# A change to a kernel

A Trainium2 kernel in raw Bass. Each change is traced through the code before it is run; then its result is given, and at the end why.

## The inputs

From the reference program:

~~~python
kernel_name = 'mk_xattn_ffn_d1_seqx_r8_c3f5f6'
~~~

The reference program's inputs, by name, type and shape:

~~~text
x: float32 [4, 512, 128]
ctx_1024: float32 [4, 77, 128]
mask_BxS2_bf0: bool [4, 77]
L0_xattn_Wq: float32 [128, 128]
L0_xattn_bq: float32 [128]
L0_xattn_Wk: float32 [128, 128]
L0_xattn_bk: float32 [128]
L0_xattn_Wv: float32 [128, 128]
L0_xattn_bv: float32 [128]
L0_xattn_Wo: float32 [128, 128]
L0_xattn_bo: float32 [128]
L0_ffn_w_r1: float32 [128, 32]
L0_ffn_b_r1: float32 [32]
L0_ffn_w_r2: float32 [32, 8]
L0_ffn_b_r2: float32 [8]
L0_ffn_w_h1: float32 [128, 32]
L0_ffn_b_h1: float32 [32]
L0_ffn_w_h2: float32 [32, 1]
L0_ffn_b_h2: float32 [1]
L0_ffn_expert_w1: float32 [8, 256, 64]
L0_ffn_expert_b1: float32 [8, 64]
L0_ffn_expert_w2: float32 [8, 64, 384]
L0_ffn_expert_b2: float32 [8, 384]
L0_ffn_w_s1: float32 [256, 64]
L0_ffn_b_s1: float32 [64]
L0_ffn_w_s2: float32 [64, 384]
L0_ffn_b_s2: float32 [384]
L0_ffn_shared_weight: float32 []
L0_ffn_w_f1: float32 [128, 256]
L0_ffn_b_f1: float32 [256]
L0_ffn_w_f2: float32 [256, 128]
L0_ffn_b_f2: float32 [128]
L0_ffn_integration_weight: float32 [128]
L0_ffn_mu: float32 [128]
~~~

## The kernel

This version passes the check below. Parts that the changes do not touch are left out, as marked.

~~~python
from contextlib import ExitStack
import numpy as np
import concourse.bass as bass
from concourse import mybir
F32 = mybir.dt.float32
F32R = mybir.dt.float32r
BF16 = mybir.dt.bfloat16
U32 = mybir.dt.uint32
U8 = mybir.dt.uint8
ACT = mybir.ActivationFunctionType
ALU = mybir.AluOpType
AX_X = mybir.AxisListType.X
P = 128
B, S, D = 4, 512, 128
KL = 77
NH, DH = 16, 8
NG = 4
NS = 4
ROWS = 32
ONE_ROW = 3 * DH
NT = S // P
E, H = 8, 64
NK = E * H // P
NB = B
ONE_UNIT = H
LAST = 2 * NB - 1
NEG = -float(2 ** 100)
EPS = 1e-5
DT = 0.1
EXP_LN, GELU_TANH = 6, 10
G_BANKS = 3
MASK_ROUNDED = (3, 5, 7, 8)
POOL_CLEARS = 9
KEYS_CLEARED = 5
# ... lines 35 to 49 left out
PLACES = {
# ... lines 51 to 53 left out
    "S": ((-16.04, None, -15.64, None), 0.75), "mT": ((-3.14, -2.18, None, None), 0),
    "sc": ((-1.83, None, None, None), 1), "exp": ((None, 0, None, None), 1), "pv": ((1.57, None, None, None), 1),
    "ev": ((None, 15.7, 16.99, None), 0), "norm": ((None, None, 17.18, None), 0),
    "o": ((19.11, None, 20.07, None), 0), "o2r": ((None, 20.0, None, None), 0), "o2x": ((None, None, 22.19, None), 0),
    "x2T": ((24.03, 25.17, None, None), 0), "r1": ((25.21, 26.09, None, None), 0),
    "lg": ((27.34, None, 27.87, None), 0), "lge": ((None, 29.66, None, None), 0),
    "lgx": ((None, None, 29.75, 33.39), 0), "bc": ((34.03, 34.63, 35.42, None), 1.21),
}
SETUP = {
    "selmax": ((None, None, -12.24, None), 0), "clear": ((None, None, -61.93, None), 0),
    "vecs": ((-4.61, -1.21, None, None), 0), "prep": ((None, None, -40.09, None), 0),
    "cols": ((-35.68, -33.14, None, None), 0), "ctxT": ((-41.13, -34.9, None, None), 0),
    "kput": ((None, -30.295, None, None), 0.01), "kproj": ((-34.86, -30.31, -30.84, None), 0.01),
    "vproj": ((-17.39, None, -16.97, None), 0), "setup2": ((None, 0.78, 1.31, None), 0),
    "w2split": ((None, None, None, -3.1), 0), "w1split": ((None, None, None, 8.32), 0),
}
FIRST_FFN = {
# ... lines 71 to 75 left out
STEP = 24
FFN_PLACES = {
# ... lines 78 to 88 left out
TAIL = (("h1", "f1a", "f1b"), ("h2", "f2"))
LAST_FFN = {
    ("known", 7, 0): (None, None, None, 192.22), ("sp", 7, 2): (None, 183.61, None, None),
    ("gt", 7, 2): (None, 195.38, None, None), ("mix", 7, 2): (None, None, 194.55, None),
    ("fin", 6, 0): (198.24, None, 194.99, None),
}
ENGINES = ("pe", "act", "dve", "pool")
STAGE_COUNT = {"q": NG, "S": NG * NT, "sc": NH, "exp": NH, "pv": NH, "bc": 4, "kproj": NG, "kput": NG}
def engine_order(engine):
    e = ENGINES.index(engine)
    placed = []
    for table, batches in ((PLACES, B), (SETUP, 1)):
        for stage, (at, pitch) in table.items():
            if at[e] is not None:
                placed += [(at[e] + NH * b + pitch * k, (stage, b, k)) for b in range(batches) for k in range(STAGE_COUNT.get(stage, 1))]
    placed += [(at[e], key) for key, at in FIRST_FFN.items() if at[e] is not None]
    placed.sort(key=lambda item: item[0])
    order = [key for at, key in placed]
    placed = [(STEP * s + at[e], (stage, s, k)) for (stage, k), at in FFN_PLACES.items() if at[e] is not None for s in range(2 * NB)]
    placed += [(at[e], ("known", LAST, 0)) for key, at in LAST_FFN.items() if key[0] == "known" and at[e] is not None]
    placed = [(LAST_FFN[key][e] if key in LAST_FFN else at, key) for at, key in placed]
    placed = [(at, key) for at, key in placed if key not in order and (key[0] != "fin" or key[1] >= NB)]
    placed.sort(key=lambda item: item[0])
    return order + [key for at, key in placed]
def act_steps(stage, i, k):
    if stage == "tail":
        return len(TAIL[k]) * len(parts(i))
    if stage in ("gt", "halves"):
        return 1 if i < NB else 3 if (stage, i, k) == ("gt", LAST, 2) else 2
    return {"ln1r": 2, "cols": 3, "vecs": 2, "ctxT": 1, "kput": 2, "kproj": 1, "setup2": 1, "xT": 1, "q": 1, "mT": 1, "exp": 1, "ev": 1, "o2r": 2,
            "x2T": 1, "r1": 1, "lge": 1, "bc": 1, "w1": NK + 1, "sp": 3}.get(stage, 0)
def dve_steps(stage, i, k):
    if stage == "mix":
        return (4, 3, 8)[k] if i < NB else (5, 4, 10 if i < LAST else 11)[k]
    if stage == "fin":
        return len(parts(i))
    if stage == "tail":
        return 2 * len(parts(i))
    if stage == "bc":
        return k % 2
    return {"ln1": 9, "ln1x": 8, "clear": 13, "prep": 10, "selmax": 1, "kproj": 3, "vproj": NG, "setup2": 10, "q": 1, "S": 1, "ev": 1, "norm": 2,
            "o": 10, "o2x": 8, "lg": 11, "lgx": 4, "round": 1, "mask": 2 * NK}.get(stage, 0)
def pool_steps(stage, i, k):
    if stage == "halves":
        return 1 if i < NB else 2
    return {"xbo": 1, "w1split": 2, "lgx": 4, "w2split": 2, "low": NK if k < 2 else 1, "add": 2, "known": 2}.get(stage, 0)
def max_read(s, k):
    return 1
def parts(s):
    return [slice(0, S)] if s < 2 * NB - 1 else [slice(0, S // 2), slice(S // 2, S)]
class Done:
    def __init__(self, order, steps, total=0):
        self.before, self.steps = {}, steps
        for stage in order:
            self.before[stage] = total
            total += steps(*stage)
    def __call__(self, stage, b, k=0, i=None):
        return self.before[(stage, b, k)] + (self.steps(stage, b, k) if i is None else i)
def bank_jobs(order):
    jobs, used, turn = {}, [0] * G_BANKS, 0
    for stage, b, k in order:
# ... lines 150 to 155 left out
        elif stage in ("cols", "vecs", "ctxT", "kproj", "vproj", "xT", "q", "mT", "S", "o", "x2T", "r1", "lg", "bc"):
# ... lines 157 to 165 left out
def xattn_moe_kernel(nc, x, ctx, mask, Wq, bq, Wk, bk, Wv, bv, Wo, bo, w_r1, b_r1, w_r2, b_r2, w_h1, b_h1,
# ... lines 167 to 170 left out
    act_at, dve_at = Done(order["act"], act_steps), Done(order["dve"], dve_steps)
    pool_at = Done(order["pool"], pool_steps, POOL_CLEARS + 1)
    with ExitStack() as stack:
        def sb(name, shape, dt=F32):
            return stack.enter_context(nc.sbuf_tensor(name, shape, dt))
        def sem(name):
            return stack.enter_context(nc.semaphore(name))
# ... lines 178 to 180 left out
        ones = sb("ones", [P, P])
# ... lines 182 to 186 left out
        rs = sb("rs", [P, 2, 5, NT])
        xn = sb("xn", [P, 2, NT, D])
        xnT = sb("xnT", [P, 2, S])
        taken = sb("taken", [P, 2, S], F32R)
        qs = sb("qs", [P, 2, NG, S], F32R)
        KB = sb("KB", [P, B, NG, NS, KL], F32R)
        VB = sb("VB", [P, B, NS, NG, ROWS])
        OB = sb("OB", [P, NG, ROWS])
        ctx_tok = sb("ctx_tok", [P, B, D])
        ctxT = sb("ctxT", [P, B * KL])
        bv_row = sb("bv_row", [KL, D])
        mask_words = sb("mask_words", [1, B * KL // 4], U32)
        mask_row = sb("mask_row", [1, B * KL])
        sel_mask = sb("sel_mask", [1, NS, ROWS])
        qk_rows = sb("qk_rows", [2 * NG, NS, DH])
        qk_arr = sb("qk_arr", [2 * NG, NS, ROWS])
        qk_cols = sb("qk_cols", [P, 2, NG])
        qk_taken = sb("qk_taken", [P, 2, NG])
        W_att = sb("W_att", [P, 4, D])
        Wq_sb, Wk_sb, Wv_sb, Wo_sb = (W_att[:, i, :] for i in range(4))
        WqA = sb("WqA", [P, NG, NS, ROWS])
        WkA = sb("WkA", [P, NG, NS, ROWS])
        sel_max = sb("sel_max", [P, NH, KL], F32R)
        m_tok = sb("m_tok", [P, 2, NT, P])
        mT = sb("mT", [P, 2, S], F32R)
        PT = sb("PT", [P, 3, S])
        rden = sb("rden", [P, S])
        oT = sb("oT", [P, 2, S])
        w_r1_sb = sb("w_r1_sb", [P, D // 4])
        w_r2_sb = sb("w_r2_sb", [D // 4, E])
        br2_row = sb("br2_row", [P, E])
        hr = sb("hr", [D // 4, S])
# ... lines 219 to 225 left out
        vec_rows = sb("vec_rows", [V_END, P])
        cols = sb("cols", [P, V_END])
# ... lines 228 to 235 left out
        b2_s = sb("b2_s", [P, 3 * D], BF16)
        wf1_sb = sb("wf1_sb", [P, 2 * D])
        wf2_sb = sb("wf2_sb", [P, 2, D])
        wh1_sb = sb("wh1_sb", [P, P])
        wh2_col = sb("wh2_col", [P, 1])
        wh2_sb = sb("wh2_sb", [P, P])
        xT = sb("xT", [P, NB, S])
        Wb = sb("Wb", [P, 2, NB, S])
        Ib = sb("Ib", [P, 2, NB, S], BF16)
        OH = sb("OH", [P, 2, NB, S], BF16)
        hid = sb("hid", [P, NK + 1, S])
        w2_in = hid[:].rearrange("p j s -> p (j s)")[:, 0:(NK + 1) * 3 * D].rearrange("p (j o) -> p j o", o=3 * D)
# ... lines 248 to 250 left out
        b2_rep = staged[0:3 * E, 3 * S:3 * S + 3 * D]
        shared_hi = sb("shared_hi", [P, S], F32R)
        keys_split = Wb[:].rearrange("p u b s -> p (u b s)")[:, 0:2 * B * KL].rearrange("p (i b k) -> p i b k", i=2, b=B)
        mask_hi = qs[:].rearrange("p u g s -> p (u g) s")
        mask_lo = KB[:].rearrange("p b g j k -> p (b g j k)")[:, 0:2 * NK * S].rearrange("p (u s) -> p u s", s=S)
        shared_lo = taken[:, 0, :]
        vT = VB[:].rearrange("p b j g r -> p b (j g r)")
        flat = [t[:].rearrange("p u t d -> p u (t d)") for t in (xn, m_tok)]
        st_b, st_g = [flat[0][:, 0, :], xnT[:, 1, :]], [flat[1][:, u, :] for u in range(2)]
        st_a = [t[:].rearrange("p g j r -> p (g j r)") for t in (WqA, WkA)]
        acc_g, acc_a = oT[:, 0, :], xnT[:, 0, :]
        nerr, tmp = ctx_tok[:].rearrange("p b d -> p (b d)"), W_att[:].rearrange("p w d -> p (w d)")
        x_hi, x_lo = (sel_max[:].rearrange("p h k -> p (h k)")[:, i * S:(i + 1) * S] for i in range(2))
        v_hi, v_lo = taken[:, 1, :], mT[:, 0, :]
        xnext, hh = oT[:, 1, :], flat[0][:, 1, :]
        fh = diag_w[:].rearrange("p u t d -> p u (t d)")
        th, rf, zf = rden, PT[:, 0, :], PT[:, 1, :]
        bank = [stack.enter_context(nc.psum_tensor(f"bank{i}", [P, 512], F32)) for i in range(8)]
        G = bank[0:3]
        ST = bank[3:6]
        NUM, DEN = bank[6], bank[7]
        CT = [[bank[3], bank[4], bank[5]], [bank[6], bank[7], bank[2]]]
        const_in, vec_in, attw_in, ctx_in, proj_in, ffnw_in = (
            sem(n) for n in ("const_in", "vec_in", "attw_in", "ctx_in", "proj_in", "ffnw_in"))
        x_in = [sem(f"x_in{b}") for b in range(B)]
        out_done = sem("out_done")
        act_done, dve_done, pool_done = sem("act_done"), sem("dve_done"), sem("pool_done")
        bank_full = [sem(f"bank_full{i}") for i in range(G_BANKS)]
        scores_full, pv_done, stream_full = sem("scores_full"), sem("pv_done"), sem("stream_full")
        block = stack.enter_context(nc.Block())
        N_VEC, N_ATT, N_CTX, N_PROJ, N_FFN = 9, 5, 1, 5, 19
        def chunks(s):
            return 2 if s < NB else 3
        def chunk_order(s, k):
            return [0, 2, 1] if (s, k) == (LAST, 2) else [0, 1, 2][:chunks(s)] if k < 2 else [1, 2, 0] if s >= NB else [1, 0]
        def chunk_no(s, k, q):
            if k == 2 and q < chunks(s):
                q = chunk_order(s, k).index(q)
            return sum(3 * chunks(i) for i in range(s)) + k * chunks(s) + q
# ... lines 290 to 303 left out
        before = {}
# ... lines 305 to 309 left out
        def await_product(eng, key):
            i, n = jobs[key]
            eng.wait_ge(bank_full[i], n + 1)
            return G[i]
        @block.sync
        def _(sp):
            def load(dst, src, signal):
                with nc.allow_non_contiguous_dma(reason="small parameters"):
                    sp.dma_start(dst, src).then_inc(signal, 16)
            def row(v):
                return v.rearrange("(a n) -> a n", a=1)
# ... lines 321 to 324 left out
            load(Wq_sb, Wq, attw_in)
            load(qk_rows[0:NG], bq.rearrange("(j g d) -> g j d", j=NS, g=NG), attw_in)
            load(qk_rows[NG:2 * NG], bk.rearrange("(j g d) -> g j d", j=NS, g=NG), attw_in)
            load(mask_words[:], row(mask), attw_in)
            load(Wv_sb, Wv, proj_in)
            load(bv_row[:], bv.partition_broadcast(KL), proj_in)
            load(Wo_sb, Wo, proj_in)
            load(bo_row[:], bo.partition_broadcast(P), proj_in)
            load(br2_row[:], b_r2.partition_broadcast(P), proj_in)
            load(x_tok[:, 1], x[1].rearrange("(t p) d -> p t d", p=P), x_in[1])
            sp.wait_ge(pool_done, 4)
            load(vec_rows[V_B1:V_B1 + 4, :], e_b1.rearrange("(k e) h -> k (e h)", e=2), vec_in)
            load(vec_rows[V_BS1:V_BS1 + 1, 0:H], row(b_s1), vec_in)
# ... lines 338 to 362 left out
            for b in range(B):
                cut = parts(NB + b)
                for h, part in enumerate(cut):
                    sp.wait_ge(dve_done, dve_at("fin", NB + b, 0, h + 1))
                    tiles = slice(part.start // P, part.stop // P)
                    sp.dma_start(out[b].rearrange("(t p) d -> p t d", p=P)[:, tiles], x_tok[:, b, tiles]).then_inc(out_done, 16)
            sp.wait_ge(out_done, 16 * sum(len(parts(NB + b)) for b in range(B)))
        @block.gpsimd
        def _(pool):
            n = [0]
            def step(ins):
                ins.then_inc(pool_done, 1)
                n[0] += 1
                if n[0] > 1:
                    pool.wait_ge(pool_done, n[0] - 1)
            def clears():
                tiles = [vec_rows[:], w2_in[:, NK], wh1_sb[:], wh2_col[:], KB[:].bitcast(F32), VB[:], m_tok[:], PT[:], b2_s[:]]
                assert len(tiles) == POOL_CLEARS
                for t in tiles:
                    step(pool.memset(t, 0.0))
                pool.wait_ge(const_in, 16)
                step(pool.tensor_copy(ident_bf[:], ident))
            clears()
            for stage, b, k in order["pool"]:
                if stage == "w1split":
                    pool.wait_ge(ffnw_in, 16 * N_FFN)
                    step(pool.tensor_copy(w1_hi[:], w1_in))
                    pool.wait_ge(pool_done, n[0])
                    step(pool.tensor_tensor(w1_lo[:], w1_in, w1_hi[:].bitcast(F32), ALU.subtract))
                elif stage == "halves":
# ... lines 393 to 396 left out
                elif stage == "w2split":
                    pool.wait_ge(ffnw_in, 16 * N_FFN)
                    step(pool.tensor_copy(w2_hi[:], w2_in))
                    pool.wait_ge(pool_done, n[0])
                    step(pool.tensor_tensor(w2_lo[:], w2_in, w2_hi[:].bitcast(F32), ALU.subtract))
                elif stage == "low" and k < 2:
                    if b == 0:
                        pool.wait_ge(scores_full, B * NH)
                    else:
                        pool.wait_ge(stream_full, chunk_no(b - 1, k + 1, chunks(b - 1)))
# ... lines 407 to 414 left out
                elif stage == "known":
                    pool.wait_ge(pool_done, n[0])
                    step(pool.tensor_tensor(acc_g, acc_g, nerr, ALU.mult))
                    step(pool.tensor_tensor(acc_a, acc_a, vT[:, b % NB, :], ALU.mult))
                elif stage == "add":
                    u = (3 * b + k) % 2
                    pool.wait_ge(dve_done, dve_at("mix", b, k))
                    step(pool.tensor_tensor(acc_a, acc_a, st_b[u] if b < NB else st_a[u], ALU.add))
                    step(pool.tensor_tensor(acc_g, acc_g, st_g[u] if b < NB else st_b[u], ALU.add))
                elif stage == "xbo":
                    pool.wait_ge(proj_in, 16 * N_PROJ)
                    pool.wait_ge(dve_done, dve_at("ln1x", b))
                    step(pool.tensor_tensor(x_tok[:, b], x_tok[:, b], bo_row[:].unsqueeze(1).to_broadcast([P, NT, D]), ALU.add))
                elif stage == "lgx":
                    pool.wait_ge(dve_done, dve_at("lgx", b))
                    if b > 0:
                        pool.wait_ge(act_done, act_at("bc", b - 1, 3))
                    eye = ident.unsqueeze(1).to_broadcast([P, NT, P])
                    for slot in range(2):
# ... lines 434 to 438 left out
        def _(pe):
            def open_bank(key):
                if key in before:
                    pe.wait_ge(*read_by(before[key]))
                return G[jobs[key][0]]
            def full(key, last):
                last.then_inc(bank_full[jobs[key][0]], 1)
            def ffn_stage(stage, s, k):
                c, second = s % NB, s >= NB
                if stage == "w1":
                    if s == 0:
                        pe.wait_ge(pool_done, pool_at("w1split", 0))
                    pe.wait_ge(pool_done, pool_at("halves", s))
                    for j in range(NK + 1):
                        t = open_bank((stage, s, j))
# ... lines 454 to 459 left out
                elif stage == "w2":
                    n = 3 * s + k
                    if n == 0:
                        pe.wait_ge(act_done, act_at("exp", B - 1, NH - 1))
                    if n == 1:
                        pe.wait_ge(act_done, act_at("ev", B - 1))
                        pe.wait_ge(dve_done, dve_at("ev", B - 1))
                    if n == 3 * NB + 1:
                        pe.wait_ge(*read_by(last_g2))
# ... lines 469 to 472 left out
                    if k == 0:
                        pe.wait_ge(pool_done, pool_at("low", s, 2))
                    else:
                        pe.wait_ge(dve_done, dve_at("mask", s, k - 1))
# ... lines 477 to 515 left out
            for stage, b, k in order["pe"]:
                if (stage, b, k) in jobs and stage in PLACES | SETUP:
                    t = open_bank((stage, b, k))
                if stage == "cols":
                    pe.wait_ge(dve_done, dve_at("prep", 0))
                    pe.wait_ge(const_in, 16)
                    full((stage, b, k), pe.transpose(t[:, 0:2 * NG], qk_arr[:].rearrange("p j r -> p (j r)"), ident[0:2 * NG, 0:2 * NG]))
                elif stage == "vecs":
                    pe.wait_ge(vec_in, 16 * N_VEC)
                    full((stage, b, k), pe.transpose(t[:, 0:V_END], vec_rows[:], ident[0:V_END, 0:V_END]))
                elif stage == "ctxT":
                    pe.wait_ge(const_in, 16)
                    pe.wait_ge(ctx_in, 16 * N_CTX)
                    for i in range(B):
                        last = pe.transpose(t[:, i * KL:(i + 1) * KL], ctx_tok[0:KL, i, :], ident[0:KL, 0:KL])
                    full((stage, b, k), last)
                elif stage == "kproj":
                    pe.wait_ge(act_done, act_at("ctxT", 0))
                    pe.wait_ge(dve_done, dve_at("prep", 0))
                    pe.matmul(t[:, 0:B * KL], lhsT=WkA[:, k], rhs=ctxT[:], start=True, stop=False)
                    full((stage, b, k), pe.matmul(t[:, 0:B * KL], lhsT=sel_mask[0:1], rhs=mask_row[0:1], start=False, stop=True))
                elif stage == "vproj":
                    pe.wait_ge(proj_in, 16 * N_PROJ)
                    for i in range(B):
                        last = pe.matmul(t[0:KL, i * D:(i + 1) * D], lhsT=ctxT[:, i * KL:(i + 1) * KL], rhs=Wv_sb, start=True, stop=True)
                    full((stage, b, k), last)
                elif stage == "xT":
                    pe.wait_ge(dve_done, dve_at("ln1x", b))
                    for i in range(NT):
                        last = pe.transpose(t[:, i * P:(i + 1) * P], xn[:, 0, i, :], ident)
                    full((stage, b, k), last)
                elif stage == "q":
                    pe.wait_ge(act_done, act_at("xT", b))
                    full((stage, b, k), pe.matmul(t[:], lhsT=WqA[:, k], rhs=xnT[:, b % 2, :], start=True, stop=True))
                elif stage == "S":
                    g, i = k // NT, k % NT
                    if b == 0 and k == 0:
                        pe.wait_ge(dve_done, dve_at("kproj", 0, NG - 1))
                        pe.wait_ge(act_done, act_at("kput", 0, NG - 1))
                    if i == 0:
                        pe.wait_ge(dve_done, dve_at("q", b, g))
# ... lines 557 to 563 left out
                elif stage == "sc":
                    g, j, n = k // NS, k % NS, b * NH + k
                    if k == 0:
                        pe.wait_ge(act_done, act_at("mT", b))
                        pe.wait_ge(dve_done, dve_at("selmax", 0))
                    if n >= 3:
                        pe.wait_ge(act_done, act_at("exp", (n - 3) // NH, (n - 3) % NH))
                    pe.matmul(ST[n % 3][0:KL, :], lhsT=KB[:, b, g, j, :], rhs=qs[:, b % 2, g, :], start=True, stop=False)
                    pe.matmul(ST[n % 3][0:KL, :], lhsT=sel_max[:, NG * j + g, :], rhs=mT[:, b % 2, :],
                              start=False, stop=True).then_inc(scores_full, 1)
                elif stage == "pv":
                    g, j, n = k // NS, k % NS, b * NH + k
                    if b == 0 and k == 0:
                        pe.wait_ge(dve_done, dve_at("vproj", 0))
                    if b > 0 and k == 0:
                        pe.wait_ge(act_done, act_at("ev", b - 1))
                        pe.wait_ge(dve_done, dve_at("ev", b - 1))
                    pe.wait_ge(act_done, act_at("exp", b, k))
                    pe.matmul(NUM[ROWS * j:ROWS * (j + 1), :], lhsT=VB[:, b, j, g, :], rhs=PT[:, n % 3, :],
                              start=(g == 0), stop=(g == NG - 1))
                    pe.matmul(DEN[ROWS * j:ROWS * (j + 1), :], lhsT=OB[:, g, :], rhs=PT[:, n % 3, :],
                              start=(g == 0), stop=(g == NG - 1)).then_inc(pv_done, 1)
                elif stage == "o":
                    pe.wait_ge(dve_done, dve_at("norm", b))
                    for i in range(NT):
                        last = pe.matmul(t[:, i * P:(i + 1) * P], lhsT=oT[:, b % 2, i * P:(i + 1) * P], rhs=Wo_sb, start=True, stop=True)
                    full((stage, b, k), last)
# ... lines 591 to 595 left out
                elif stage == "r1":
                    if b == 0:
                        pe.wait_ge(ffnw_in, 16 * N_FFN)
                    pe.wait_ge(act_done, act_at("x2T", b))
                    full((stage, b, k), pe.matmul(t[0:D // 4, :], lhsT=w_r1_sb[:], rhs=xT[:, b, :], start=True, stop=True))
# ... lines 601 to 605 left out
                elif stage == "bc":
                    pe.wait_ge(pool_done, pool_at("lgx", b, 0, k + 1))
                    if k % 2 == 0:
                        last = pe.matmul(t[:], lhsT=ones[:], rhs=diag_w[:, k // 2], start=True, stop=True)
# ... lines 610 to 615 left out
        def _(act):
            n = [0]
            def step(ins):
                ins.then_inc(act_done, 1)
                n[0] += 1
                if n[0] > 1:
                    act.wait_ge(act_done, n[0] - 1)
            def settle():
                act.wait_ge(act_done, n[0])
            def rstd(r):
                step(act.activation(rs[:, r, 0, :], rs[:, r, 3, :], ACT.Ln))
                settle()
                step(act.activation(rs[:, r, 1, :], rs[:, r, 0, :], ACT.Exp, scale=-0.5))
            loaded = [None]
            def functions(chosen):
                if loaded[0] != chosen:
                    act.add_instruction(mybir.InstLoadActFuncSet(name=nc.get_next_instruction_name(), act_func_set_id=chosen, ins=[], outs=[]))
                    loaded[0] = chosen
# ... lines 634 to 636 left out
            for stage, b, k in order["act"]:
                if stage in needs:
                    functions(needs[stage])
                if stage == "ln1r":
                    act.wait_ge(dve_done, dve_at("ln1", b))
                    rstd(0)
                elif stage == "cols":
# ... lines 644 to 658 left out
                elif stage in ("kproj", "q"):
                    t = await_product(act, (stage, b, k))
                    act.wait_ge(act_done, act_at("cols", 0))
                    use = splits.index((stage, b, k))
                    if use >= 2:
# ... lines 664 to 668 left out
                elif stage == "kput":
                    act.wait_ge(dve_done, dve_at("kproj", 0, k, 1))
                    act.wait_ge(pool_done, KEYS_CLEARED)
                    for j in (0, 1):
                        r = slice(ROWS * j, ROWS * (j + 1))
# ... lines 674 to 677 left out
                        await_product(act, ("q", b - 2, NG - 1))
                    step(act.activation(xnT[:, b % 2, :], t[:], ACT.Copy))
                elif stage == "ev":
                    act.wait_ge(pv_done, NH * (b + 1))
                    if b >= 2:
                        await_product(act, ("o", b - 2, 0))
                    step(act.activation(oT[:, b % 2, :], NUM[:], ACT.Copy))
                elif stage == "mT":
                    t = await_product(act, (stage, b, k))
                    if b >= 2:
                        act.wait_ge(scores_full, NH * (b - 1))
                    step(act.activation(mT[:, b % 2, :], t[:], ACT.Copy, scale=-1.0))
                elif stage == "exp":
                    i = b * NH + k
                    act.wait_ge(scores_full, i + 1)
                    if i == 0:
                        act.wait_ge(pool_done, POOL_CLEARS)
                    if i >= 3:
                        act.wait_ge(pv_done, i - 2)
                    step(act.activation(PT[0:KL, i % 3, :], ST[i % 3][0:KL, :], ACT.Exp, scale=float(DH) ** -0.5))
                elif stage == "o2r":
                    act.wait_ge(dve_done, dve_at("o", b))
                    rstd(1)
                elif stage == "x2T":
                    t = await_product(act, (stage, b, k))
                    step(act.activation(xT[:, b, :], t[:], ACT.Copy))
# ... lines 704 to 714 left out
                elif stage == "halves":
                    s, c = b, b % NB
                    if s == 0:
                        act.wait_ge(scores_full, B * NH)
                        act.wait_ge(dve_done, dve_at("q", B - 1, NG - 1))
                    else:
# ... lines 721 to 726 left out
                elif stage == "w1":
                    s = b
                    if s > 0:
                        act.wait_ge(dve_done, dve_at("mask", s - 1, 1))
                        act.wait_ge(pool_done, pool_at("low", s - 1, 2))
                    else:
                        act.wait_ge(pool_done, pool_at("w2split", 0))
                    for j in range(NK + 1):
                        t = await_product(act, (stage, s, j))
# ... lines 736 to 774 left out
                elif stage == "sp":
# ... lines 776 to 779 left out
                    if k == 0 and b > 0:
                        act.wait_ge(pool_done, pool_at("add", b - 1, 1))
                    if i == -2:
                        act.wait_ge(bank_full[jobs[("xT", B - 1, 0)][0]], jobs[("xT", B - 1, 0)][1] + 1)
                    act.wait_ge(stream_full, chunk_no(b, k, 0) + 1)
                    step(act.activation(st_b[u], CT[u][0][:], ACT.Abs))
# ... lines 786 to 792 left out
        def _(dve):
            n = [0]
            def step(ins):
                ins.then_inc(dve_done, 1)
                n[0] += 1
                if n[0] > 1:
                    dve.wait_ge(dve_done, n[0] - 1)
            def settle():
                dve.wait_ge(dve_done, n[0])
            def row_stats(r, src):
                for t in range(NT):
                    step(dve.bn_stats(stats[:, r, t, :], src[:, t, :]))
                settle()
                for t in range(NT):
                    step(dve.bn_aggr(mv[:, r, t, :], stats[:, r, t, :]))
                settle()
                step(dve.tensor_scalar(rs[:, r, 3, :], mv[:, r, :, 1], EPS, None, ALU.add))
            def norm_rows(r, src):
                v, y, s1, y2 = rs[:, r, 3, :], rs[:, r, 1, :], rs[:, r, 2, :], rs[:, r, 4, :]
                step(dve.tensor_tensor(s1, y, y, ALU.mult))
                settle()
                step(dve.tensor_tensor(s1, s1, v, ALU.mult))
                settle()
                step(dve.tensor_scalar(s1, s1, -0.5, 1.5, ALU.mult, ALU.add))
                settle()
                step(dve.tensor_tensor(y2, y, s1, ALU.mult))
                settle()
                for t in range(NT):
                    step(dve.tensor_scalar(xn[:, r, t, :], src[:, t, :], mv[:, r, t, 0:1], rs[:, r, 4, t:t + 1],
                                           ALU.subtract, ALU.mult))
            for stage, b, k in order["dve"]:
# ... lines 824 to 826 left out
                elif stage == "ln1x":
                    dve.wait_ge(act_done, act_at("ln1r", b))
                    if b > 0:
                        await_product(dve, ("xT", b - 1, 0))
                    norm_rows(0, x_tok[:, b])
                elif stage == "clear":
                    for t in (WqA[:], WkA[:], qk_arr[:], sel_mask[:], OB[:]):
                        step(dve.memset(t, 0.0))
                    step(dve.memset(ones[:], 1.0))
                    step(dve.memset(ones_bf[:], 1.0))
                    step(dve.memset(qk_arr[0:NG, :, ONE_ROW:ONE_ROW + 1], 1.0))
                    step(dve.memset(sel_mask[0:1, :, ONE_ROW:ONE_ROW + 1], 1.0))
                    for g in range(NG):
                        step(dve.memset(OB[:, g, DH * g:DH * (g + 1)], 1.0))
                elif stage == "prep":
                    dve.wait_ge(attw_in, 16 * N_ATT)
                    settle()
                    for arr, w in ((WkA, Wk_sb), (WqA, Wq_sb)):
                        wv = w[:].rearrange("p (j g d) -> p g j d", j=NS, g=NG)
                        for part in range(3):
# ... lines 847 to 853 left out
                elif stage in ("kproj", "q"):
# ... lines 855 to 857 left out
                    if stage == "q":
                        if b >= 2:
                            dve.wait_ge(scores_full, NH * (b - 2) + NS * (k + 1))
                        step(dve.scalar_tensor_tensor(qs[:, b % 2, k, :], t[:], qk_cols[:, 0, k:k + 1], high, ALU.add, ALU.subtract))
                    else:
                        if k >= 2:
                            dve.wait_ge(act_done, act_at("kput", 0, k - 2))
                        step(dve.scalar_tensor_tensor(
                            keys_split[:, k % 2], t[:, 0:B * KL].rearrange("p (b k) -> p b k", b=B), qk_cols[:, 1, k:k + 1],
                            high[:, 0:B * KL].rearrange("p (b k) -> p b k", b=B), ALU.add, ALU.subtract))
                        settle()
                        dve.wait_ge(pool_done, KEYS_CLEARED)
                        for j in (2, 3):
                            r = slice(ROWS * j, ROWS * (j + 1))
                            step(dve.tensor_copy(KB[r, :, k, j, :], keys_split[r, k % 2]))
                elif stage == "vproj":
                    t = await_product(dve, (stage, b, k))
                    dve.wait_ge(pool_done, POOL_CLEARS)
                    for g in range(NG):
                        step(dve.tensor_tensor(
                            VB[0:KL, :, :, g, DH * g:DH * (g + 1)],
                            t[0:KL, :].rearrange("p (b j g d) -> p b j g d", b=B, j=NS, g=NG)[:, :, :, g, :],
                            bv_row[:].rearrange("p (j g d) -> p j g d", j=NS, g=NG)[:, :, g, :].unsqueeze(1).to_broadcast([KL, B, NS, DH]),
                            ALU.add))
                elif stage == "setup2":
                    dve.wait_ge(ffnw_in, 16 * N_FFN)
                    dve.wait_ge(act_done, act_at("setup2", 0))
                    step(dve.tensor_copy(hid[H:P, NK, :], ident[H:P, ONE_UNIT:ONE_UNIT + 1].to_broadcast([P - H, S])))
                    step(dve.tensor_scalar(half[:, 0:1], bh2[:], 0.5, None, ALU.mult))
                    step(dve.tensor_scalar(half[:, 1:2], cols[:, V_IW:V_IW + 1], 0.5, None, ALU.mult))
# ... lines 888 to 898 left out
                elif stage == "S":
                    g, i = k // NT, k % NT
                    if b >= 2 and k == 0:
                        await_product(dve, ("mT", b - 2, 0))
                    elif k == 0:
                        dve.wait_ge(pool_done, POOL_CLEARS)
                    t = await_product(dve, (stage, b, k))
                    heads = m_tok[:, b % 2, i, 0:NH].rearrange("p (j g) -> p g j", g=NG)[:, g, :]
                    step(dve.tensor_reduce(heads, t[:, 0:NS * KL].rearrange("p (j k) -> p j k", j=NS), AX_X, ALU.max))
                elif stage == "ev":
                    dve.wait_ge(pv_done, NH * (b + 1))
                    step(dve.tensor_copy(rden[:], DEN[:]))
                elif stage == "norm":
                    settle()
                    step(dve.reciprocal(rden[:], rden[:]))
                    settle()
                    dve.wait_ge(act_done, act_at("ev", b))
                    step(dve.tensor_tensor(oT[:, b % 2, :], oT[:, b % 2, :], rden[:], ALU.mult))
                elif stage == "o":
                    t = await_product(dve, (stage, b, k))
                    dve.wait_ge(pool_done, pool_at("xbo", b))
                    step(dve.tensor_tensor(x_tok[:, b].rearrange("p t d -> p (t d)"), t[:], x_tok[:, b].rearrange("p t d -> p (t d)"), ALU.add))
                    settle()
                    row_stats(1, x_tok[:, b])
                elif stage == "o2x":
                    dve.wait_ge(act_done, act_at("o2r", b))
                    if b > 0:
                        await_product(dve, ("x2T", b - 1, 0))
                    norm_rows(1, x_tok[:, b])
                elif stage == "lg":
# ... lines 929 to 932 left out
                    if b > 0:
                        dve.wait_ge(pool_done, pool_at("lgx", b - 1))
                    for i in range(NT):
                        step(dve.max(mx[:, i, :], logits[:, i, :]))
# ... lines 937 to 950 left out
                elif stage == "bc" and k % 2:
                    dve.wait_ge(act_done, act_at("bc", b, k))
                    step(dve.tensor_scalar(OH[:, k // 2, b, :], Ib[:, k // 2, b, :], cst[:, C_ONEHOT:C_ONEHOT + 1], None, ALU.is_equal))
                elif stage == "round":
                    if b > 0:
                        dve.wait_ge(stream_full, chunk_no(b - 1, 1, 0))
                        dve.wait_ge(pool_done, pool_at("low", b - 1, 2))
                    dve.wait_ge(act_done, act_at("w1", b))
                    step(dve.tensor_copy(shared_hi[:], hid[:, NK, :]))
                elif stage == "mask":
# ... lines 961 to 963 left out
                    else:
                        dve.wait_ge(scores_full, B * NH)
                    if (s, k) > (0, 0):
                        dve.wait_ge(pool_done, pool_at("low", s if k else s - 1, 1 - k))
                    def rounded(j):
                        step(dve.tensor_copy(mask_hi[:, k * NK + j, :], masked[:, j, :]))
# ... lines 970 to 1070 left out
INPUTS = ["x", "ctx_1024", "mask_BxS2_bf0", "L0_xattn_Wq", "L0_xattn_bq", "L0_xattn_Wk", "L0_xattn_bk", "L0_xattn_Wv",
# ... lines 1072 to 1076 left out
def kernel(**inputs):
# ... lines 1078 to 1081 left out
    for name in INPUTS + ["shape_constants"]:
# ... lines 1083 to 1088 left out
        args.append(nc.dram_tensor(f"in_{name}_dram", a.shape, mybir.dt.from_np(a.dtype), kind="ExternalInput").ap())
    args.append(nc.dram_tensor("out_0_dram", (B, S, D), F32, kind="ExternalOutput").ap())
# ... lines 1091 to 1094 left out
~~~

## The check

Each version is built for the chip and then run in the instruction-level simulator with its race detector on. The run must end, and the outputs must be finite and agree with the reference within bounds. A version can fail by a data race, a semaphore race, a deadlock, NaN or inf, wrong values, a read of memory that it has not written, or a refusal by the build. The simulator fills memory that was never written with NaN and refuses most reads of bytes that still belong to an earlier tile.

## Change 1, to the kernel above

~~~diff
--- before.py
+++ after.py
@@ -57,9 +57,10 @@
     "o": ((19.11, None, 20.07, None), 0), "o2r": ((None, 20.0, None, None), 0), "o2x": ((None, None, 22.19, None), 0),
     "x2T": ((24.03, 25.17, None, None), 0), "r1": ((25.21, 26.09, None, None), 0),
     "lg": ((27.34, None, 27.87, None), 0), "lge": ((None, 29.66, None, None), 0),
-    "lgx": ((None, None, 29.75, 33.39), 0), "bc": ((34.03, 34.63, 35.42, None), 1.21),
+    "vput": ((None, None, None, -8), 0), "lgx": ((None, None, 29.75, 33.39), 0), "bc": ((34.03, 34.63, 35.42, None), 1.21),
 }
 SETUP = {
+    "ones": ((None, None, None, -50), 0),
     "selmax": ((None, None, -12.24, None), 0), "clear": ((None, None, -61.93, None), 0),
     "vecs": ((-4.61, -1.21, None, None), 0), "prep": ((None, None, -40.09, None), 0),
     "cols": ((-35.68, -33.14, None, None), 0), "ctxT": ((-41.13, -34.9, None, None), 0),
@@ -93,6 +94,7 @@
     ("fin", 6, 0): (198.24, None, 194.99, None),
 }
 ENGINES = ("pe", "act", "dve", "pool")
+PAIRED = {"sc": (0, -0.9), "pv": (0.9, 0)}
 STAGE_COUNT = {"q": NG, "S": NG * NT, "sc": NH, "exp": NH, "pv": NH, "bc": 4, "kproj": NG, "kput": NG}
 def engine_order(engine):
     e = ENGINES.index(engine)
@@ -100,7 +102,8 @@
     for table, batches in ((PLACES, B), (SETUP, 1)):
         for stage, (at, pitch) in table.items():
             if at[e] is not None:
-                placed += [(at[e] + NH * b + pitch * k, (stage, b, k)) for b in range(batches) for k in range(STAGE_COUNT.get(stage, 1))]
+                placed += [(at[e] + NH * b + pitch * k + PAIRED.get(stage, (0, 0))[k % 2], (stage, b, k))
+                           for b in range(batches) for k in range(STAGE_COUNT.get(stage, 1))]
     placed += [(at[e], key) for key, at in FIRST_FFN.items() if at[e] is not None]
     placed.sort(key=lambda item: item[0])
     order = [key for at, key in placed]
@@ -115,7 +118,7 @@
         return len(TAIL[k]) * len(parts(i))
     if stage in ("gt", "halves"):
         return 1 if i < NB else 3 if (stage, i, k) == ("gt", LAST, 2) else 2
-    return {"ln1r": 2, "cols": 3, "vecs": 2, "ctxT": 1, "kput": 2, "kproj": 1, "setup2": 1, "xT": 1, "q": 1, "mT": 1, "exp": 1, "ev": 1, "o2r": 2,
+    return {"ln1r": 2, "cols": 3, "vecs": 2, "ctxT": 1, "kput": 2, "kproj": 1, "setup2": 1, "xT": 1, "q": 1, "mT": 1, "exp": 1, "ev": NS, "o2r": 2,
             "x2T": 1, "r1": 1, "lge": 1, "bc": 1, "w1": NK + 1, "sp": 3}.get(stage, 0)
 def dve_steps(stage, i, k):
     if stage == "mix":
@@ -126,14 +129,21 @@
         return 2 * len(parts(i))
     if stage == "bc":
         return k % 2
-    return {"ln1": 9, "ln1x": 8, "clear": 13, "prep": 10, "selmax": 1, "kproj": 3, "vproj": NG, "setup2": 10, "q": 1, "S": 1, "ev": 1, "norm": 2,
+    return {"ln1": 9, "ln1x": 8, "clear": 8, "prep": 10, "selmax": 1, "kproj": 3, "vproj": 1, "setup2": 10, "q": 1, "S": 1, "ev": NS, "norm": 2,
             "o": 10, "o2x": 8, "lg": 11, "lgx": 4, "round": 1, "mask": 2 * NK}.get(stage, 0)
 def pool_steps(stage, i, k):
     if stage == "halves":
         return 1 if i < NB else 2
-    return {"xbo": 1, "w1split": 2, "lgx": 4, "w2split": 2, "low": NK if k < 2 else 1, "add": 2, "known": 2}.get(stage, 0)
+    return {"xbo": 1, "w1split": 2, "lgx": 4, "w2split": 2, "low": NK if k < 2 else 1, "add": 2, "known": 2, "ones": 2 * NG, "vput": 2 * NG}.get(stage, 0)
 def max_read(s, k):
     return 1
+def place_of(j):
+    return 2 * (j % 2) + j // 2
+def num_rows(j):
+    return slice(ROWS * place_of(j), ROWS * (place_of(j) + 1))
+def den_rows(j):
+    other = place_of(j) ^ 1
+    return slice(ROWS * other, ROWS * (other + 1))
 def parts(s):
     return [slice(0, S)] if s < 2 * NB - 1 else [slice(0, S // 2), slice(S // 2, S)]
 class Done:
@@ -190,8 +200,8 @@
         taken = sb("taken", [P, 2, S], F32R)
         qs = sb("qs", [P, 2, NG, S], F32R)
         KB = sb("KB", [P, B, NG, NS, KL], F32R)
-        VB = sb("VB", [P, B, NS, NG, ROWS])
-        OB = sb("OB", [P, NG, ROWS])
+        VO = sb("VO", [P, 2, NS, NG, 2, ROWS])
+        values = sb("values", [KL, B, D])
         ctx_tok = sb("ctx_tok", [P, B, D])
         ctxT = sb("ctxT", [P, B * KL])
         bv_row = sb("bv_row", [KL, D])
@@ -209,7 +219,7 @@
         sel_max = sb("sel_max", [P, NH, KL], F32R)
         m_tok = sb("m_tok", [P, 2, NT, P])
         mT = sb("mT", [P, 2, S], F32R)
-        PT = sb("PT", [P, 3, S])
+        PT = sb("PT", [P, 4, S])
         rden = sb("rden", [P, S])
         oT = sb("oT", [P, 2, S])
         w_r1_sb = sb("w_r1_sb", [P, D // 4])
@@ -254,7 +264,7 @@
         mask_hi = qs[:].rearrange("p u g s -> p (u g) s")
         mask_lo = KB[:].rearrange("p b g j k -> p (b g j k)")[:, 0:2 * NK * S].rearrange("p (u s) -> p u s", s=S)
         shared_lo = taken[:, 0, :]
-        vT = VB[:].rearrange("p b j g r -> p b (j g r)")
+        vT = VO[:].rearrange("p u j g h r -> p (u j g h r)").rearrange("p (b n) -> p b n", b=B)
         flat = [t[:].rearrange("p u t d -> p u (t d)") for t in (xn, m_tok)]
         st_b, st_g = [flat[0][:, 0, :], xnT[:, 1, :]], [flat[1][:, u, :] for u in range(2)]
         st_a = [t[:].rearrange("p g j r -> p (g j r)") for t in (WqA, WkA)]
@@ -268,7 +278,7 @@
         bank = [stack.enter_context(nc.psum_tensor(f"bank{i}", [P, 512], F32)) for i in range(8)]
         G = bank[0:3]
         ST = bank[3:6]
-        NUM, DEN = bank[6], bank[7]
+        PV = bank[6:8]
         CT = [[bank[3], bank[4], bank[5]], [bank[6], bank[7], bank[2]]]
         const_in, vec_in, attw_in, ctx_in, proj_in, ffnw_in = (
             sem(n) for n in ("const_in", "vec_in", "attw_in", "ctx_in", "proj_in", "ffnw_in"))
@@ -278,7 +288,7 @@
         bank_full = [sem(f"bank_full{i}") for i in range(G_BANKS)]
         scores_full, pv_done, stream_full = sem("scores_full"), sem("pv_done"), sem("stream_full")
         block = stack.enter_context(nc.Block())
-        N_VEC, N_ATT, N_CTX, N_PROJ, N_FFN = 9, 5, 1, 5, 19
+        N_VEC, N_ATT, N_CTX, N_PROJ, N_FFN = 9, 5, 1, 8, 19
         def chunks(s):
             return 2 if s < NB else 3
         def chunk_order(s, k):
@@ -328,7 +338,8 @@
             load(mask_words[:], row(mask), attw_in)
             load(Wv_sb, Wv, proj_in)
             load(bv_row[:], bv.partition_broadcast(KL), proj_in)
-            load(Wo_sb, Wo, proj_in)
+            for j in range(NS):
+                load(W_att[ROWS * place_of(j):ROWS * (place_of(j) + 1), 3, :], Wo[ROWS * j:ROWS * (j + 1)], proj_in)
             load(bo_row[:], bo.partition_broadcast(P), proj_in)
             load(br2_row[:], b_r2.partition_broadcast(P), proj_in)
             load(x_tok[:, 1], x[1].rearrange("(t p) d -> p t d", p=P), x_in[1])
@@ -376,7 +387,7 @@
                 if n[0] > 1:
                     pool.wait_ge(pool_done, n[0] - 1)
             def clears():
-                tiles = [vec_rows[:], w2_in[:, NK], wh1_sb[:], wh2_col[:], KB[:].bitcast(F32), VB[:], m_tok[:], PT[:], b2_s[:]]
+                tiles = [vec_rows[:], w2_in[:, NK], wh1_sb[:], wh2_col[:], KB[:].bitcast(F32), VO[:], m_tok[:], PT[:], b2_s[:]]
                 assert len(tiles) == POOL_CLEARS
                 for t in tiles:
                     step(pool.memset(t, 0.0))
@@ -421,6 +432,20 @@
                     pool.wait_ge(dve_done, dve_at("mix", b, k))
                     step(pool.tensor_tensor(acc_a, acc_a, st_b[u] if b < NB else st_a[u], ALU.add))
                     step(pool.tensor_tensor(acc_g, acc_g, st_g[u] if b < NB else st_b[u], ALU.add))
+                elif stage == "ones":
+                    pool.wait_ge(pool_done, POOL_CLEARS)
+                    for g in range(NG):
+                        for half_of in range(2):
+                            step(pool.memset(VO[:, :, 2 * half_of:2 * half_of + 2, g, 1 - half_of, DH * g:DH * (g + 1)], 1.0))
+                elif stage == "vput":
+                    pool.wait_ge(dve_done, dve_at("vproj", 0))
+                    if b >= 2:
+                        pool.wait_ge(pv_done, NH * (b - 1))
+                    for g in range(NG):
+                        for half_of in range(2):
+                            heads = slice(2 * half_of, 2 * half_of + 2)
+                            step(pool.tensor_copy(VO[0:KL, b % 2, heads, g, half_of, DH * g:DH * (g + 1)],
+                                                  values[:, b].rearrange("p (j g d) -> p j g d", j=NS, g=NG)[:, heads, g, :]))
                 elif stage == "xbo":
                     pool.wait_ge(proj_in, 16 * N_PROJ)
                     pool.wait_ge(dve_done, dve_at("ln1x", b))
@@ -573,15 +598,13 @@
                               start=False, stop=True).then_inc(scores_full, 1)
                 elif stage == "pv":
                     g, j, n = k // NS, k % NS, b * NH + k
-                    if b == 0 and k == 0:
-                        pe.wait_ge(dve_done, dve_at("vproj", 0))
+                    if k == 0:
+                        pe.wait_ge(pool_done, pool_at("vput", b))
                     if b > 0 and k == 0:
                         pe.wait_ge(act_done, act_at("ev", b - 1))
                         pe.wait_ge(dve_done, dve_at("ev", b - 1))
                     pe.wait_ge(act_done, act_at("exp", b, k))
-                    pe.matmul(NUM[ROWS * j:ROWS * (j + 1), :], lhsT=VB[:, b, j, g, :], rhs=PT[:, n % 3, :],
-                              start=(g == 0), stop=(g == NG - 1))
-                    pe.matmul(DEN[ROWS * j:ROWS * (j + 1), :], lhsT=OB[:, g, :], rhs=PT[:, n % 3, :],
+                    pe.matmul(PV[j // 2][2 * ROWS * (j % 2):2 * ROWS * (j % 2 + 1), :], lhsT=VO[:, b % 2, j, g].rearrange("p h r -> p (h r)"), rhs=PT[:, n % 4, :],
                               start=(g == 0), stop=(g == NG - 1)).then_inc(pv_done, 1)
                 elif stage == "o":
                     pe.wait_ge(dve_done, dve_at("norm", b))
@@ -681,7 +704,8 @@
                     act.wait_ge(pv_done, NH * (b + 1))
                     if b >= 2:
                         await_product(act, ("o", b - 2, 0))
-                    step(act.activation(oT[:, b % 2, :], NUM[:], ACT.Copy))
+                    for j in range(NS):
+                        step(act.activation(oT[num_rows(j), b % 2, :], PV[j // 2][num_rows(j), :], ACT.Copy))
                 elif stage == "mT":
                     t = await_product(act, (stage, b, k))
                     if b >= 2:
@@ -692,9 +716,9 @@
                     act.wait_ge(scores_full, i + 1)
                     if i == 0:
                         act.wait_ge(pool_done, POOL_CLEARS)
-                    if i >= 3:
-                        act.wait_ge(pv_done, i - 2)
-                    step(act.activation(PT[0:KL, i % 3, :], ST[i % 3][0:KL, :], ACT.Exp, scale=float(DH) ** -0.5))
+                    if i >= 4:
+                        act.wait_ge(pv_done, i - 3)
+                    step(act.activation(PT[0:KL, i % 4, :], ST[i % 3][0:KL, :], ACT.Exp, scale=float(DH) ** -0.5))
                 elif stage == "o2r":
                     act.wait_ge(dve_done, dve_at("o", b))
                     rstd(1)
@@ -830,14 +854,12 @@
                         await_product(dve, ("xT", b - 1, 0))
                     norm_rows(0, x_tok[:, b])
                 elif stage == "clear":
-                    for t in (WqA[:], WkA[:], qk_arr[:], sel_mask[:], OB[:]):
+                    for t in (WqA[:], WkA[:], qk_arr[:], sel_mask[:]):
                         step(dve.memset(t, 0.0))
                     step(dve.memset(ones[:], 1.0))
                     step(dve.memset(ones_bf[:], 1.0))
                     step(dve.memset(qk_arr[0:NG, :, ONE_ROW:ONE_ROW + 1], 1.0))
                     step(dve.memset(sel_mask[0:1, :, ONE_ROW:ONE_ROW + 1], 1.0))
-                    for g in range(NG):
-                        step(dve.memset(OB[:, g, DH * g:DH * (g + 1)], 1.0))
                 elif stage == "prep":
                     dve.wait_ge(attw_in, 16 * N_ATT)
                     settle()
@@ -872,13 +894,7 @@
                             step(dve.tensor_copy(KB[r, :, k, j, :], keys_split[r, k % 2]))
                 elif stage == "vproj":
                     t = await_product(dve, (stage, b, k))
-                    dve.wait_ge(pool_done, POOL_CLEARS)
-                    for g in range(NG):
-                        step(dve.tensor_tensor(
-                            VB[0:KL, :, :, g, DH * g:DH * (g + 1)],
-                            t[0:KL, :].rearrange("p (b j g d) -> p b j g d", b=B, j=NS, g=NG)[:, :, :, g, :],
-                            bv_row[:].rearrange("p (j g d) -> p j g d", j=NS, g=NG)[:, :, g, :].unsqueeze(1).to_broadcast([KL, B, NS, DH]),
-                            ALU.add))
+                    step(dve.tensor_tensor(values[:], t[0:KL, :].rearrange("p (b d) -> p b d", b=B), bv_row[:].unsqueeze(1).to_broadcast([KL, B, D]), ALU.add))
                 elif stage == "setup2":
                     dve.wait_ge(ffnw_in, 16 * N_FFN)
                     dve.wait_ge(act_done, act_at("setup2", 0))
@@ -907,7 +923,8 @@
                     step(dve.tensor_reduce(heads, t[:, 0:NS * KL].rearrange("p (j k) -> p j k", j=NS), AX_X, ALU.max))
                 elif stage == "ev":
                     dve.wait_ge(pv_done, NH * (b + 1))
-                    step(dve.tensor_copy(rden[:], DEN[:]))
+                    for j in reversed(range(NS)):
+                        step(dve.tensor_copy(rden[num_rows(j), :], PV[j // 2][den_rows(j), :]))
                 elif stage == "norm":
                     settle()
                     step(dve.reciprocal(rden[:], rden[:]))
~~~

### Trace

1. Hunks, in order.
- `PLACES`/`SETUP`: new Pool stages `vput` (per batch, at -8) and `ones` (at -50).
- `PAIRED` with `engine_order`: odd `sc` moves 0.9 earlier, even `pv` 0.9 later.
- Step tables: `ev` becomes NS on ACT and DVE, `clear` 8, `vproj` 1, `ones` and `vput` 2*NG. New `place_of`, `num_rows`, `den_rows`.
- Buffers: `VB` and `OB` go, `VO` and `values` come, `PT` has 4 slots, `vT` is re-viewed over `VO`, `PV = bank[6:8]`.
- Loads: `Wo` in four row blocks, `N_PROJ` 8. `clears` zeroes `VO`.
- Pool bodies for `ones` and `vput`; PE `pv` becomes one 64-column matmul that waits on `vput`.
- ACT `ev` copies four quadrants; `exp` uses `i % 4` and `pv_done >= i - 3`. DVE `clear`, `vproj` and `ev` are rewritten.

2. Do the step counts match the bodies? `clear`: 4 zero memsets, `ones`, `ones_bf`, `qk_arr` and `sel_mask` make 8. `ones` and `vput` run 4 x 2 = 8 = 2*NG. `vproj` has one step and `ev` four on each engine. Loads on `proj_in` are Wv, bv_row, four of Wo, bo_row and br2_row, which is 8. All counts agree.

3. Does the packed matmul put heads where the readers look? `VO[:, b % 2, j, g]` gives 2 x 32 = 64 stationary columns. `vput` writes values into half j // 2, and `ones` fills the other half. The output starts at partition 64*(j % 2), so values land at 64*(j % 2) + 32*(j // 2) = 32*`place_of(j)`. For j = 0, 1, 2, 3 the places are 0, 2, 1, 3, and the denominators are at 1, 3, 0, 2, which is `place ^ 1`. `Wo` rows are loaded into the same places. The layout agrees.

4. Does one group's `start` clear another's bits? In bank 6, j = 0 covers quadrants 0-1 and j = 1 covers 2-3; bank 7 does likewise for j = 2 and 3. The Trainium skill (PSUM page) says `first_mm` clears the bank times the written quadrants. Each quadrant has one group open, started at g = 0, so the sums survive.

5. Can ACT and DVE collide in `ev`? ACT reads quadrants 0 and 2 of bank 6 and 1 and 3 of bank 7. DVE reads 3 and 1 of bank 6 and 2 and 0 of bank 7. The two sets are disjoint by quadrant, which the same page reports as clean on silicon.

6. Who writes the new bytes before the first read? `VO` is zeroed in `clears`, then `ones` waits `pool_done >= POOL_CLEARS`. `vput` waits on `vproj`, which writes all of `values[0:77]`. The fourth `PT` slot is cleared with the rest, and `exp` 0 waits for POOL_CLEARS. `pv` waits `pool_at("vput", b)`, which lies after `ones` in Pool's count. For b >= 2 `vput` waits `pv_done >= 16*(b - 1)`, so the last reader of its slot has finished. `VO` holds 2*4*4*2*32 = 2048 elements, as `VB` did, so `vT` fits. SBUF growth is 2 KiB for `PT` plus 2 KiB for `values` less 512 B for `OB`, 3.5 KiB per partition; the total cannot be formed from the printed lines. Pool operands are all in SBUF.

7. Is the `PT` slot reuse right? Slot i % 4 was last read by pv number i - 4, so pv numbers 0 to i - 4 must be done, which is a count of i - 3. The wait states exactly that.

8. Now the order that `PAIRED` produces, first trips. PE positions for batch 0: sc0 -1.83, sc1 -1.73, sc2 0.17, sc3 0.27, sc4 2.17, sc5 2.27, pv0 2.47, pv1 2.57, sc6 4.17, sc7 4.27, pv2 4.47. ACT positions: exp k at k. sc5 waits exp 2, which needs only sc2. sc7 waits exp 4, which waits `pv_done >= 1`, and pv0 stands earlier on PE. No cycle arises here.

9. Middle trip: sc9 at 6.27 waits exp 6, which needs `pv_done >= 3`. pv2, the third, is at 4.47. This also runs.

10. The batch edge is different because ACT has `ev` between the exps. Positions around it:
- PE: sc(1,0) 14.17, sc(1,1) 14.27, pv(0,12) 14.47, pv(0,13) 14.57, sc(1,2) 16.17, sc(1,3) 16.27, pv(0,14) 16.47, pv(0,15) 16.57.
- ACT: exp(0,15) 15, ev(0) 15.7, exp(1,0) 16.

The value for sc(1,3) is -1.83 + 16 + 3 - 0.9 = 16.27. For pv(0,15) it is 1.57 + 15 + 0 = 16.57, and for pv(0,14) it is 1.57 + 14 + 0.9 = 16.47.

11. What does sc(1,3) wait for? n = 16 + 3 = 19, and `pe.wait_ge(act_done, act_at("exp", (n - 3) // NH, (n - 3) % NH))` names exp(1,0). `act_at` counts every ACT step up to it, the four of ev(0) included.

12. What does ACT need to get there? ev(0) is in front of exp(1,0), and begins with `act.wait_ge(pv_done, NH * (b + 1))`, that is `pv_done >= 16`. When PE stands at sc(1,3) it has issued pv(0,0) to pv(0,13), so `pv_done` can reach 14 at most. The two missing increments come from pv(0,14) and pv(0,15), which follow sc(1,3) in PE's stream.

13. Can anything break the circle? `pv_done` is incremented only by the `pv` matmul among the printed lines. Waits stand in an engine's own program, so PE does not pass the wait at sc(1,3), and ACT does not pass the wait at ev(0). `act_done` is raised only by ACT's `step`. Could another sort key intervene? The order is plainly `placed.sort(key=lambda item: item[0])`, with no later rearrangement of these stages. Before the change sc(1,3) was at 17.17, after pv(0,15) at 16.57, so the circle did not exist. The shift of odd `sc` by -0.9 creates it.

14. Remaining places. sc(1,2), n = 18, waits exp(0,15), which is before ev(0), so it passes. DVE `ev` sits at 16.99 and waits for the same 16 products, so it stalls too. `bank_jobs` and `read_by` are partly left out; neither bears on these two waits.

15. Weighing: the layout, counts, written bytes and quadrants hold. The stall at the first batch edge depends on no timing: PE at sc(1,3) waits for exp(1,0), ACT at ev(0) waits for pv(0,15), and pv(0,15) is behind sc(1,3). No output is stored by then. The forecast is a deadlock on every schedule.

Verdict before the run: it deadlocks (chance of passing: 3 in 100).

### Result

The version deadlocked.

~~~text
DeadlockException: Deadlock detected!
simulate(): machine quiescent with 35 timeline(s) still parked — deadlock:
  core 0 I-101: parked on SemWait { wait: SyncWait { sync_type: semaphore, id: 112, ant_name: Some("dve_done"), wait_mode: sem_ge_imm, wait_value: Some(574), wait_reg: None }, receive_overhead_ns: 0 }
  core 0 I-214: parked on SemWait { wait: SyncWait { sync_type: semaphore, id: 118, ant_name: Some("pv_done"), wait_mode: sem_ge_imm, wait_value: Some(16), wait_reg: None }, receive_overhead_ns: 35 }
  core 0 I-2634: parked on SemWait { wait: SyncWait { sync_type: semaphore, id: 118, ant_name: Some("pv_done"), wait_mode: sem_ge_imm, wait_value: Some(16), wait_reg: None }, receive_overhead_ns: 8 }
[cut]
~~~

## Trying a fix

Steps 10 to 13 found this circle. Both printed waits for `pv_done` 16 fit `ev` of batch 0 on ACT or DVE, or `vput` of batch 2; the owner of `dve_done` 574 is cut off. ACT `ev` must follow exp(b+1,0), which needs only `pv_done` 13.

~~~diff
--- before.py
+++ after.py
@@ -54,5 +54,5 @@
     "S": ((-16.04, None, -15.64, None), 0.75), "mT": ((-3.14, -2.18, None, None), 0),
     "sc": ((-1.83, None, None, None), 1), "exp": ((None, 0, None, None), 1), "pv": ((1.57, None, None, None), 1),
-    "ev": ((None, 15.7, 16.99, None), 0), "norm": ((None, None, 17.18, None), 0),
+    "ev": ((None, 16.05, 16.99, None), 0), "norm": ((None, None, 17.18, None), 0),
     "o": ((19.11, None, 20.07, None), 0), "o2r": ((None, 20.0, None, None), 0), "o2x": ((None, None, 22.19, None), 0),
     "x2T": ((24.03, 25.17, None, None), 0), "r1": ((25.21, 26.09, None, None), 0),
~~~

At 16.05 ACT `ev` follows exp(1,0), whose slot needs pv(0,12), already earlier on PE. So sc(1,3) passes and pv(0,14) and pv(0,15) follow. The next wait, sc(1,4) for exp(1,1), stands behind them; later edges repeat this. Step counts follow the order, and no space is added. The risk is a left-out ACT stage between 15.7 and 16.05, or a left-out wait that guards the reuse of `VO` as `vT`, which the deadlock would have hidden. Chance of passing: 77 in 100.

The patched version passed the check.

The pass confirms that ACT `ev` at 16.05, behind exp(b+1,0), ends the deadlock; the patched version was not run on a chip. It cures the fault without a new wait and gives up starting ACT's `ev` ahead of that exp. "must follow exp(b+1,0)" is too strong: a smaller shift of odd `sc` in `PAIRED` would also mend it. "needs only `pv_done` 13" is false: exp(1,0) also waits for `scores_full` 17, and 13 holds for b = 0.

## Why change 1 failed

The deciding rule is that an engine does not pass a wait in its own program; the Trainium skill's architecture page gives each engine its own instruction stream and program counter. In the kernel before the change, sc(1,3) was at 17.17, after pv(0,15) at 16.57, so every product that ACT's `ev` counts was ahead of it.

A chip would hang too (not run): the Trainium skill, on debugging hangs, lists an unsatisfiable set of semaphore waits as a usual cause.

The trace in hindsight. Steps 10 to 13 decided it, and they hold. Step 14 left out a third wait for 16 products, Pool's `vput` of batch 2. The patched version keeps the packed matmul, the `VO` layout, the split `ev` and the four `PT` slots, so the doubts closed in steps 3 to 7 pass the simulator; that settles nothing for the chip. Step 14 named left-out `bank_jobs` and `read_by` but did not rest on them.

To carry over. When a change moves instructions in a hand-placed engine order, retrace the batch edge, where another engine's stream holds a wait for the whole batch: every product that wait counts must be issued before the first instruction that depends on what follows it.
